# A change to a kernel

A Trainium2 kernel in raw Bass. Each change is traced through the code before it is run; then its result is given, and at the end why.

## The inputs

From the reference program:

~~~python
kernel_name = 'mk_flamingo_gated_d4_seqx_r8_b2ec23'
~~~

The reference program's inputs, by name, type and shape:

~~~text
x: float32 [16, 56, 256]
ctx_512: float32 [16, 1500, 64]
g_xattn: float32 [4]
g_ffn: float32 [4]
L0_xattn_Wq: float32 [256, 256]
L0_xattn_Wkv_expand: float32 [512, 64]
L0_xattn_Wout: float32 [256, 256]
L0_ffn_gate_w: float32 [64, 256]
L0_ffn_e_bias: float32 [64]
L0_ffn_w1: float32 [64, 128, 256]
L0_ffn_w2: float32 [64, 256, 128]
L0_ffn_shared_up_w: float32 [512, 256]
L0_ffn_shared_down_w: float32 [256, 512]
L1_xattn_Wq: float32 [2048, 256]
L1_xattn_w_kc_q: float32 [16, 128, 192]
L1_xattn_w_kc_kv: float32 [16, 128, 64]
L1_xattn_W_qr: float32 [16, 192, 64]
L1_xattn_W_kr: float32 [16, 64, 64]
L1_xattn_Wo: float32 [256, 2048]
L1_ffn_w_gate: float32 [1024, 256]
L1_ffn_w_up: float32 [1024, 256]
L1_ffn_w_down: float32 [256, 1024]
L1_ffn_ln_weight: float32 [1024]
L2_xattn_Wq: float32 [2048, 256]
L2_xattn_w_kc_q: float32 [16, 128, 192]
L2_xattn_w_kc_kv: float32 [16, 128, 64]
L2_xattn_W_qr: float32 [16, 192, 64]
L2_xattn_W_kr: float32 [16, 64, 64]
L2_xattn_Wo: float32 [256, 2048]
L2_ffn_gate_w: float32 [16, 256]
L2_ffn_w_gate: float32 [16, 176, 256]
L2_ffn_w_up: float32 [16, 176, 256]
L2_ffn_w_down: float32 [16, 256, 176]
L3_xattn_Wq: float32 [2048, 256]
L3_xattn_w_kc_q: float32 [16, 128, 192]
L3_xattn_w_kc_kv: float32 [16, 128, 64]
L3_xattn_W_qr: float32 [16, 192, 64]
L3_xattn_W_kr: float32 [16, 64, 64]
L3_xattn_Wo: float32 [256, 2048]
L3_ffn_rms_weight: float32 [256]
L3_ffn_router_w: float32 [256, 8]
L3_ffn_w_gate: float32 [8, 256, 128]
L3_ffn_w_up: float32 [8, 256, 128]
L3_ffn_w_down: float32 [8, 128, 256]
L3_ffn_sw_gate: float32 [256, 128]
L3_ffn_sw_up: float32 [256, 128]
L3_ffn_sw_down: float32 [128, 256]
~~~

## The kernel

This version passes the check below. Parts that the changes do not touch are left out, as marked.

~~~python
from itertools import count
import numpy as np
import concourse.bass as bass
from concourse import mybir
F32, F32R, BF16 = mybir.dt.float32, mybir.dt.float32r, mybir.dt.bfloat16
ALU = mybir.AluOpType
ACT = mybir.ActivationFunctionType
AX = mybir.AxisListType
P = 128
B, S, D = 16, 56, 256
T = B * S
NT = T // P
KD = D // P
HT = T // 2
L, DC = 1500, 64
NL, LP = 12, 125
H = 16
K1 = 128
DQ, DQH = 192, 96
# ... lines 20 to 22 left out
E3, TOP3 = 8, 2
NB0, NB2, NB3 = E0 + 4, E2 * I2 // P, E3 + 1
# ... lines 25 to 30 stand in the diff
    def __init__(self, nc, name, events, after=None):
        self.sem = after.sem if after else nc.alloc_semaphore(name)
        first = after.last if after else 0
        self.value = {k: first + n + 1 for n, k in enumerate(events)}
        self.last = first + len(self.value)
    def at(self, *event):
        return self.sem, self.value[event]
class Own:
    def __init__(self, nc, name):
        self.sem, self.value = nc.alloc_semaphore(name), 0
    def up(self):
        self.value += 1
        return self.sem, 1
    def now(self):
        return self.sem, self.value
# ... lines 46 to 53 left out
    def sem(self, *load):
        return self.sems[self.slot[load]]
    def at(self, *load):
        return self.sems[self.slot[load]], self.value[load]
class Memory:
    def __init__(self, nc):
        self.nc, self.at, self.end, self.n = nc, (nc.sbuf_base + 31) // 32 * 32, nc.sbuf_usable_end, 0
    def take(self, name, shape, dt):
        size = int(np.prod(shape[1:])) * (2 if dt == BF16 else 4)
        self.n += 1
        t = self.nc.alloc_sbuf_tensor_at(f"{name}_{self.n}", list(shape), dt, offset=self.at)
        self.at += (size + 31) // 32 * 32
        assert self.at <= self.end, (name, self.at, self.end)
        return t
# ... lines 68 to 71 left out
    return np.repeat(np.sin(angle), 2, axis=-1).astype(f), np.repeat(np.cos(angle), 2, axis=-1).astype(f)
def constants():
# ... lines 74 to 80 left out
    c["cos_k"] = cos.reshape(LP, NL * DC)
    c["sin_k"] = signed.reshape(LP, NL * DC)
    sin, cos = rope_tables(S, DQ)
# ... lines 84 to 104 stand in the diff
    c["sel3"] = (rows == np.arange(E3)[None, :]).astype(f)
    return c
# ... lines 107 to 129 left out
    order = [("fetch", n) for n in range(3)] + [("split", 0), ("split", 1)]
# ... lines 131 to 157 left out
def core_order(merged):
    units = [(j, c) for j in range(NT) for c in range(3)]
    makes = [("make", 0, mt, c) for c in range(2) for mt in range(H // 2)] if merged else []
    order = makes[:H // 2]
# ... lines 162 to 170 left out
    for b in range(B):
# ... lines 172 to 176 left out
        for phase, quota in enumerate(((2, 2, 2, 1),) * 3):
# ... lines 178 to 199 left out
            if phase == 2:
                order.append(("add", b, 9))
                if b > 0:
                    order.append(("div", b - 1))
# ... lines 204 to 212 stand in the diff
        for task, behind in (("hidden", 0), ("down", 4), ("turn", 3), ("in", -2), ("apply", 5), ("ynorm", 6), ("rms", 1),
                             ("quant", 2)):
            if 0 <= k - behind < NT and not (task == "in" and k + 2 < 2):
                order.append((task, k - behind))
        for _ in range(2):
# ... lines 218 to 224 left out
CORES, CORE0 = {n: core_order(n != 2) for n in (1, 2, 3)}, core0_order()
FFN = {0: expert_order(NB0, NB0 - E0, 8, context_order() + fold_order(1, 2), False),
# ... lines 227 to 229 left out
FFN1 = FFN1_FOLD[0] + bit_order(FFN1_FOLD[1:])
# ... lines 231 to 243 left out
        elif t[0] in ("fu", "fm", "fg", "fa", "cturn", "in", "ynorm"):
# ... lines 245 to 257 left out
def build(nc, io, out, steps=8):
    mem = Memory(nc)
    psum = nc.alloc_psum_tensor("psum", [P, 8, 512], F32)
    X = mem.take("X", [P, NT, D], F32)
# ... lines 262 to 264 left out
    ident = mem.take("ident", [P, P], F32)
    ones = mem.take("ones", [P, P], F32)
# ... lines 267 to 272 left out
    norm_at = mem.at
    Y = mem.take("Y", [P, NT, D], F32)
    norm_end = mem.at
# ... lines 276 to 285 left out
    def at(where):
        mem.at = where
# ... lines 288 to 294 left out
    assert mem.at <= w1_at
    at(base)
    Wo0 = mem.take("WoT", [16, H, D], F32)
# ... lines 298 to 303 stand in the diff
    K1t = [mem.take("K1", [P, L], F32R) for _ in range(3)]
    after_k1 = mem.at
# ... lines 306 to 313 left out
    turned = [mem.take("turned", [DQH, 2, HT], F32) for _ in range(4)]
    at(folded_at)
    Q1 = [mem.take("Q1", [P, T], F32R) for _ in range(2)]
    Q2 = [mem.take("Q2", [P, T], F32R) for _ in range(2)]
# ... lines 318 to 321 left out
    bd = mem.take("bd", [NT, T], F32)
    K2t = [mem.take("K2", [P, L], F32R) for _ in range(2)]
    NE = 8
    E = [mem.take("E", [P, T], F32) for _ in range(NE - 1)]
    RS = mem.take("RS", [P, HT], F32)
    mx = mem.take("mx", [P, 2, NT * 3], F32)
    nm = mem.take("nm", [P, 2, NT], F32)
    at(norm_at)
    SA = [mem.take("SA", [P, T], F32) for _ in range(2)]
    assert mem.at <= norm_end
    at(folded_at + 3 * 4 * T)
    E.append(mem.take("E", [P, T], F32))
    assert mem.at <= base
# ... lines 335 to 367 stand in the diff
    assert mem.at <= w1_at
    at(w1_at)
# ... lines 370 to 380 left out
        for _ in range(FOLD_BUFS[layer]):
# ... lines 382 to 399 left out
    for f in (0, 2, 3):
# ... lines 401 to 407 left out
        rows, wide = (P, E0) if f == 0 else (64, E2 * I2 if f == 2 else E3)
# ... lines 409 to 445 left out
        if f == 0:
            cos, sin = mem.take("cos_k", [P, NL * DC], F32), mem.take("sin_k", [P, NL * DC], F32)
            raw = [mem.take("ctx_raw", [P, NL, DC], F32) for _ in range(2)]
# ... lines 449 to 454 left out
    def done(order, *kinds):
        return [t[1:] for t in order if t[0] in kinds]
    tiles = range(NT)
    rounds = [(r, i) for r in range(8) for i in tiles]
    turns = [(r, i) for r in (0, 1, 2, 4, 5, 6, 8) for i in tiles]
    layers = (1, 2, 3)
# ... lines 461 to 464 left out
    once = [()]
    def per_core(*kinds):
        return [(n, *t[1:]) for n, t in cores if t[0] in kinds]
    def per_ffn(*kinds):
        return [(f, *t[1:]) for f, t in f_order if t[0] in kinds]
    def flag(name, events, after=None):
        return Flag(nc, name, events, after)
    met = count(1)
    meet = flag("stage_met", [])
    act_own, dve_own, pool_own = (Own(nc, n) for n in ("act_own", "dve_own", "pool_own"))
# ... lines 475 to 478 left out
    fg_made, g_set = flag("fg_made", done(folds, "fg")), flag("g_set", done(folds, "fg"))
    fm_made, mh_set, ml_set = (flag(n, fm0 + done(folds, "fm")) for n in ("fm_made", "mh_set", "ml_set"))
    fa_made, ah_set, al_set = (flag(n, fm0 + done(folds, "fa")) for n in ("fa_made", "ah_set", "al_set"))
    q_tiles = [(0, mt, c) for mt in range(H // 2) for c in range(2)]
# ... lines 483 to 507 stand in the diff
    valued = flag("", per_core("values"), valued0)
    o_divided = flag("o_divided", per_core("div"))
    out_tiles = [(n, i) for n in range(4) for i in tiles]
# ... lines 511 to 523 left out
    squared = flag("squared", [u for u in per_ffn("gate") if not SWIGLU[u[0]]])
    hh_set, hl_set, downed = (flag(n, per_ffn("gate")) for n in ("hh_set", "hl_set", "downed"))
# ... lines 526 to 547 stand in the diff
    bq_turn, terms_set, turned_set = (flag("", turn_units, x) for x in (gate_made, rms_in, rms_out))
    uq_made, uq_set = (flag("", [(i,) for i in range(H)], x) for x in (up_made, sg_set))
    sq_set, ms_set, rms_set = flag("", once, ss_set), flag("", once, c_set), flag("", once, turned_set)
    z_set = flag("", [(i,) for i in tiles], xq_set)
    def one(name, per=1, loads=((),), after=None):
        return Landed(nc, name, 1, [(0, x) for x in loads], per, after)
    ident_in, x_in, g_in = one("ident"), one("x"), one("vectors", 2)
    fold0_m, fold0_a = one("tables_a", 2), one("tables_b", 2)
    fold_loads = [(n, p) for n in layers for p in range(H // 2)]
    ring = lambda name, per, loads: Landed(nc, name, 2, [(p % FOLD_BUFS[n], (n, p)) for n, p in loads], per)
    fold_r, fold_m = ring("fold_r", 1, fold_loads), ring("fold_m", 2, fold_loads)
    fold_a = ring("fold_a", 2, [x for x in fold_loads if x[0] != 2])
# ... lines 560 to 572 stand in the diff
    ws_in = Landed(nc, "ws", 4, [(n % 4, (f, n)) for f, n in per_ffn("fetch")])
    x_stored = one("out")
    def upper_free(f, use):
        kind, key = use[0], use[1:]
# ... lines 577 to 586 left out
    for f, order in ((0, FFN[0]), (1, FFN1), (2, FFN[2]), (3, FFN[3])):
        uses = upper_uses(order, f)
        for m, use in enumerate(uses):
# ... lines 590 to 605 left out
    def tok(i):
        return slice(i * P, (i + 1) * P)
    half = [slice(c * HT, (c + 1) * HT) for c in range(2)]
# ... lines 609 to 616 left out
    def sp_fold(e, n, p):
        src = lambda name: io[f"a{n}_{name}"][:, 2 * p:2 * p + 2]
# ... lines 619 to 631 left out
        e.dma_start(buf["wv"][:, :, :], src("Wv")).then_inc(fold_m.sem(n, p), 16)
# ... lines 633 to 636 left out
        e.dma_start(buf["wq"][:, :, :], src("Wq")).then_inc(fold_a.sem(n, p), 16)
        e.dma_start(buf["wc"][:, :, :, :], src("WcT")).then_inc(fold_a.sem(n, p), 16)
    def sp_attention(e, n):
        if n > 0:
            sp_keys(e, n, 0)
            if n != 2:
                sp_keys2(e, n, 0)
# ... lines 644 to 657 stand in the diff
            if n == 2:
                sp_keys(e, n, 1)
# ... lines 660 to 665 left out
        if n == 1:
            for k, name in enumerate(("f1_gate", "f1_up", "f1_down")):
                e.dma_start(raws[k][:, :], io[name]).then_inc(wraw_in.sem(k), 16)
# ... lines 669 to 694 left out
                            io["ctx"][b].rearrange("(p j) d -> p (j d)", j=NL)).then_inc(raw_in.sem(b), 16)
# ... lines 696 to 702 left out
    def sp_bits(e):
        e.dma_start(lw[:, :], io["f1_ln"].rearrange("(a n) -> a n", a=1).broadcast_to([P, I1])).then_inc(ln_in.sem(), 16)
        begun = False
        for kind, *t in FFN1:
            if kind == "fload":
                sp_fold(e, *t)
            elif not begun:
                begun = True
                for g in range(4):
                    hs = slice(4 * g, 4 * g + 4)
                    e.dma_start(Wq2[g // 2][:, 4 * (g % 2):4 * (g % 2) + 4, :], io["a2_Wq"][:, hs, :]).then_inc(heads_in.sem(g), 16)
                    e.dma_start(Wc2[:, hs, :], io["a2_Wc"][:, hs, :]).then_inc(heads_in.sem(g), 16)
        stage_end(e, next(met))
    def sync_program(e):
        e.dma_start(ident[:, :], io["ident"]).then_inc(ident_in.sem(), 16)
        e.dma_start(X[:, :, :], io["x"].rearrange("b s d -> (b s) d").rearrange("(i p) d -> p i d", p=P)).then_inc(x_in.sem(), 16)
        e.dma_start(gates[:, 0:4], io["g_xattn"].rearrange("(a n) -> a n", a=1).broadcast_to([P, 4])).then_inc(g_in.sem(), 16)
        e.dma_start(gates[:, 4:8], io["g_ffn"].rearrange("(a n) -> a n", a=1).broadcast_to([P, 4])).then_inc(g_in.sem(), 16)
        e.dma_start(Wo0[:, :, :], io["a0_WoT"]).then_inc(fold0_m.sem(), 16)
# ... lines 722 to 727 stand in the diff
            if n == 1:
# ... lines 729 to 731 left out
        e.dma_start(out.rearrange("b s d -> (b s) d").rearrange("(i p) d -> p i d", p=P), X[:, :, :]).then_inc(x_stored.sem(), 16)
# ... lines 733 to 739 left out
        bank = upper(e, f, kind, n, p)
# ... lines 741 to 796 left out
    def make_queries(e, n, mt, c, bank):
        pairs = []
        for kd in range(KD):
            o = slice(mt * P, (mt + 1) * P)
# ... lines 801 to 812 stand in the diff
                e.wait_ge(*heads_in.at(h // 4))
# ... lines 814 to 819 left out
        def turn(u):
# ... lines 821 to 845 left out
        for u in range(2 * H + 2):
            if u < 2 * H:
                turn(u)
            if u % 4 < 2 and u // 4 * 2 + 2 + u % 4 < H:
# ... lines 850 to 928 stand in the diff
            e.wait_ge(small_free.sem, m - 1)
        return 6 + m % 2
    def pe_core(e, n):
# ... lines 932 to 934 left out
        for kind, b, *t in CORES[n]:
            if kind == "make":
                m = made.index((n, *t))
                if m >= 6:
                    e.wait_ge(*q_set.at(*made[m - 6]))
# ... lines 940 to 1008 left out
    def pe_experts(e, f):
# ... lines 1010 to 1024 left out
        for kind, *t in FFN[f]:
# ... lines 1026 to 1037 left out
            elif kind == "gate" and t[0] >= free:
# ... lines 1039 to 1044 left out
                if f == 0:
                    rows, pick_e = P, m["selr"][:, x:x + 1].broadcast_to([P, P])
                elif f == 2:
                    rows = 32 + E2
                    pick_e = m["selr"][0:rows, x * P:(x + 1) * P]
                else:
                    rows = 32 + E3
# ... lines 1052 to 1104 left out
    def pe_bits(e):
        for kind, *t in FFN1:
# ... lines 1107 to 1130 left out
            elif kind == "down":
                i, = t
                bank = upper(e, 1, kind, i)
                e.wait_ge(*hqt_set.at(i, 1))
                product(e, psum[:, bank, 0:D], [(HQ[:, k, tok(i)], Wd[:, k, :]) for k in range(I1 // P)]).then_inc(down_made.sem, 1)
# ... lines 1136 to 1139 left out
    def tensor_program(e):
# ... lines 1141 to 1143 left out
        for n in range(4):
            if n == 2:
# ... lines 1146 to 1152 stand in the diff
            else:
                pe_core(e, n)
# ... lines 1155 to 1166 left out
        bank = upper_bank[f, (kind, n, p)]
# ... lines 1168 to 1188 left out
    def act_setup(e):
        e.wait_ge(*g_in.at())
        e.activation(tanh_g[:, :], gates[:, :], ACT.Tanh).then_inc(tanh_set.sem, 1)
        for i in tiles:
            act_turn(e, 0, i, 4 + i % 4)
        for p in range(H // 2):
            e.wait_ge(*fm_made.at(0, p))
# ... lines 1196 to 1205 stand in the diff
            if h >= 4:
                q = h - 4
                e.wait_ge(*bq_turn.at(q // 2 * 4 + 2 + q % 2))
            e.activation(BH[h % 4][:, :, :].rearrange("p k q -> p (k q)"), psum[:, 0, 0:KD * DQ], ACT.Copy).then_inc(bh_set.sem, 1)
        head_weights(0)
        head_weights(1)
        for u in range(2 * H + 2):
            if u % 4 < 2 and u // 4 * 2 + 2 + u % 4 < H:
                head_weights(u // 4 * 2 + 2 + u % 4)
            if u >= 2 and u % 2 == 1:
                k = (u - 2) // 2
                e.wait_ge(*uq_made.at(k))
                e.activation(QR[:, k // 2, half[k % 2]], psum[:, 5 + k % 3, 0:HT], ACT.Copy).then_inc(uq_set.sem, 1)
    def query_parts(q1, q2, b, odd, copy, low_at=0):
        cols = slice(odd * HT, (odd + 1) * HT)
# ... lines 1221 to 1256 stand in the diff
        made = [t for t in q_tiles if t[0] == n]
        for kind, b, *t in CORES[n]:
            if kind == "make":
                mt, c = t
                e.wait_ge(*q_made.at(n, mt, c))
                e.activation(QR[:, mt, half[c]], psum[:, made.index((n, mt, c)) % 6, 0:HT], ACT.Copy).then_inc(q_set.sem, 1)
            elif kind == "queries" and t[0] < 4:
                k = t[0]
                if made and b < 2 and k == 0:
                    e.wait_ge(*q_set.at(n, H // 2 - 1, b))
                if k == 0 and b >= 3:
                    e.wait_ge(*scored.at(n, b - 3, NL - 1))
                raw, high, _ = query_parts(Q1n[b % 3], Q2n[b % 2], b, k // 2, k % 2)
# ... lines 1270 to 1364 left out
    def act_bits(e):
        for kind, *t in FFN1:
# ... lines 1367 to 1389 left out
            elif kind == "rms":
                i, = t
                e.wait_ge(*rms_out.at(i))
                e.activation(Hb[:, i, :], Hb[:, i, :], ACT.Copy, scale=rr[:, i:i + 1]).then_inc(rms_scaled.sem, 1)
# ... lines 1394 to 1397 left out
    def scalar_program(e):
# ... lines 1399 to 1401 left out
        for n in range(4):
            if n == 2:
# ... lines 1404 to 1410 stand in the diff
            else:
                act_core(e, n)
# ... lines 1413 to 1423 left out
    def pool_core(e, n):
        g = {k: i for i, k in enumerate(per_core("scores"))}
        sums, lows = [], False
        for kind, b, *t in CORES[n]:
            if kind == "queries" and t[0] >= 4:
                odd = t[0] - 4
# ... lines 1430 to 1437 left out
                raw, high, low = query_parts(Q1n[b % 3], Q2n[b % 2], b, odd, odd, DC)
                e.tensor_tensor(low, raw, high.bitcast(F32), ALU.subtract).then_inc(*(pool_own.up() if odd == 0 else (q2_set.sem, 1)))
                lows = (n, b, 5)
            elif kind == "scores" and t[0] in ADDED:
# ... lines 1442 to 1450 left out
                else:
                    e.wait_ge(*sum_set.at(n, b, ADDED[ADDED.index(k) - 1]))
# ... lines 1453 to 1455 left out
                else:
                    e.wait_ge(*exp_set.at(n, b, k))
                e.tensor_tensor(SA[b % 2][0:LP, :], a[0:LP, :], x[0:LP, :], ALU.add).then_inc(sum_set.sem, 1)
# ... lines 1459 to 1471 stand in the diff
            e.tensor_tensor(CL[i % 3][:, :, :], QR[:, :, tok(i)], CH[i % 3][:, :, :].bitcast(F32), ALU.subtract).then_inc(cl_set.sem, 1)
        parts(0)
# ... lines 1474 to 1521 left out
    def gpsimd_program(e):
# ... lines 1523 to 1527 left out
        for n in range(4):
            if n == 2:
                for u in range(2 * H):
                    e.wait_ge(*terms_set.at(u))
                    if u >= 4:
                        e.wait_ge(*uq_made.at((u - 4) // 2))
# ... lines 1534 to 1540 stand in the diff
            else:
                pool_core(e, n)
# ... lines 1543 to 1550 left out
    def dve_stats(e, r, i):
        e.bn_stats(stats[:, i, :], X[:, i, :]).then_inc(*dve_own.up())
# ... lines 1553 to 1600 left out
                head_weights(u // 4 * 2 + 2 + u % 4)
    def block_diagonal(e, o, src, mask):
# ... lines 1603 to 1673 stand in the diff
        for k in K2t:
# ... lines 1675 to 1679 left out
        e.wait_ge(*bd_in.at(n))
        for kind, b, *t in CORES[n]:
            use = (n, kind, b, *t)
            if use in small_at:
                bank = 6 + small_at[use] % 2
                e.wait_ge(*small_made.at(*use))
# ... lines 1686 to 1688 left out
            elif kind == "max_total":
                e.wait_ge(*small_free.at(n, "max", b, NT - 1, 2))
                e.tensor_reduce(nm[:, b % 2, :], mx[:, b % 2, :].rearrange("p (j c) -> p j c", c=3), AX.X, ALU.max,
                                negate=True).then_inc(nm_set.sem, 1)
# ... lines 1693 to 1717 left out
    def quantise(e, raw, scale, low, high, o, signal=None):
# ... lines 1719 to 1768 left out
    def spread(x, n):
        return x[:, :].unsqueeze(2).broadcast_to([P, NT, n])
    def dve_gates(e, f):
        m = ffn[f]
        n, low = {0: (E0, E0), 2: (E2, 32), 3: (E3, 32)}[f]
# ... lines 1774 to 1806 left out
            e.tensor_scalar(m["low"][:, :, :], gm[:, :, :], 1.0, 1e30, ALU.subtract, ALU.mult).then_inc(*dve_own.up())
# ... lines 1808 to 1969 left out
    def dve_bits(e):
# ... lines 1971 to 1981 left out
        for kind, *t in FFN1:
# ... lines 1983 to 2006 left out
            elif kind == "quant":
                i, = t
                one = slice(i, i + 1)
# ... lines 2010 to 2018 left out
                e.tensor_scalar(cd[:, one], cd[:, one], tanh_g[:, 5:6], None, ALU.mult).then_inc(*dve_own.up())
                e.wait_ge(*dve_own.now())
                quantise(e, Hb[:, i, :], sh[:, one], -128.0, 127.0, Hb[:, i, :], (hq_set.sem, 1))
            elif kind == "fm":
                dve_fold_m(e, *t, upper_bank[1, (kind, *t)])
    def vector_program(e):
        met = count(1)
        dve_setup(e)
        stage_end(e, next(met))
# ... lines 2028 to 2035 stand in the diff
                dve_core(e, n)
# ... lines 2037 to 2050 left out
def layouts(i):
# ... lines 2052 to 2072 left out
    up = np.concatenate([chunks(i["L0_ffn_shared_up_w"]), chunks(i["L0_ffn_w1"].reshape(-1, D))])
# ... lines 2074 to 2081 left out
    rows = lambda w: c(w.reshape(-1, P, w.shape[-1]).transpose(1, 0, 2))
# ... lines 2083 to 2095 left out
def program(nc, arrays, steps=8):
    io = {k: nc.dram_tensor("in_" + k, v.shape, F32, kind="ExternalInput").ap() for k, v in arrays.items()}
# ... lines 2098 to 2107 left out
~~~

## The check

Each version is built for the chip and then run in the instruction-level simulator with its race detector on. The run must end, and the outputs must be finite and agree with the reference within bounds. A version can fail by a data race, a semaphore race, a deadlock, NaN or inf, wrong values, a read of memory that it has not written, or a refusal by the build. The simulator fills memory that was never written with NaN and refuses most reads of bytes that still belong to an earlier tile.

## Change 1, to the kernel above

~~~diff
--- before.py
+++ after.py
@@ -25,6 +25,7 @@
 BIG = 3.0e38
 ROUND = 1.5 * 2.0 ** 23
 CW = L // 3
+QT = 2 * S
 PAIRED = {3: (2, 3), 9: (8, 9)}
 ADDED = (1, 3, 4, 5, 6, 7, 9, 10, 11)
 class Flag:
@@ -84,21 +85,14 @@
     halves = [cos[:, :DQH], sin[:, :DQH], cos[:, DQH:], sin[:, DQH:]]
     c["rope_q"] = np.stack([x.T for x in halves], 1).astype(f)
     late = np.where(np.arange(S)[None, :] > np.arange(S)[:, None], f(-1e30), f(0))
-    s_of_q = (np.arange(NT * P) % S).reshape(NT, P).T
-    c["mask_q"] = late[s_of_q].reshape(P, NT * S).astype(f)
-    c["mask_k"] = np.tile(late.T, (1, H // 2)).astype(f)
+    c["mask_t"] = np.tile(late, (2, 8)).astype(f)
     bd = np.zeros((64, NT, P), f)
     bd[np.arange(NT), np.arange(NT)] = bd[32 + np.arange(NT), np.arange(NT)] = 1
     c["blockdiag"] = bd
     bd = np.zeros((64, NT, P), f)
-    pick = np.zeros((64, P), f)
     for n in range(2 * NT):
         bd[[n, 32 + n], n // 2] = 1
-        pick[[n, 32 + n], n % 2 * DC:(n % 2 + 1) * DC] = 1
-    c["blockdiag2"], c["pick2"] = bd, pick
-    ones = np.zeros((P, P), f)
-    ones[0:S, 0] = ones[DC:DC + S, 1] = 1
-    c["ones2"] = ones
+    c["blockdiag2"] = bd
     c["sel0"] = (np.arange(P)[:, None] % E0 == np.arange(E0)[None, :]).astype(f)
     rows = np.arange(64)[:, None] % 32
     c["sel2"] = (rows == np.arange(E2 * I2)[None, :] // I2).astype(f)
@@ -204,9 +198,12 @@
     order += [("values", B - 1, NL - 1)]
     return order + [("total", B - 1), ("div", B - 1)]
 def core0_order():
-    stages = ("queries", "max", "spread", "scores", "values", "recip", "div")
-    return [(stages[n], step - n) for step in range(B // 2 + len(stages) - 1)
-            for n in reversed(range(len(stages))) if 0 <= step - n < B // 2]
+    order = [("scores", 0), ("scores", 1)]
+    for p in range(B // 2):
+        order += [("turn", p), ("values", p)]
+        if p + 2 < B // 2:
+            order.append(("scores", p + 2))
+    return order
 def bit_order(fold):
     order, fold = [("in", 0), ("in", 1)], list(fold)
     for k in range(NT + 6):
@@ -298,6 +295,7 @@
     Wv0 = mem.take("Wv", [16, H, DC], F32)
     Wq0 = mem.take("Wq", [16, H, D], F32)
     Wk0 = mem.take("Wk", [16, H, DC], F32)
+    fold0_end = mem.at
     at(base)
     QR = mem.take("QR", [P, H // 2, T], F32)
     top = mem.at
@@ -335,33 +333,18 @@
     at(yh_at)
     SB = [mem.take("SB", [P, T], F32) for _ in range(2)]
     at(top)
-    Q10 = [*Q1, *(mem.take("Q1", [P, T], F32R) for _ in range(4))]
-    Q20 = [*Q2, *(mem.take("Q2", [P, T], F32R) for _ in range(4))]
-    bd0 = mem.take("bd", [64, T], F32)
-    RT0 = mem.take("RT", [64, P], F32R)
-    RD0 = mem.take("RD", [64, T], F32R)
-    K10 = mem.take("K1", [P, B // 2, 3, DC], F32R)
-    K20 = mem.take("K2", [P, B // 2, 3, DC], F32R)
-    mkf = mem.take("mask_k", [S, HT], F32)
-    mq = mem.take("mask_q_bf", [P, NT * S], BF16)
-    mk = mem.take("mask_k_bf", [S, HT], BF16)
+    Q0 = mem.take("Q0", [P, B, H // 2, S], F32)
+    EQ = [mem.take("EQ", [QT, 2, 8, DC], F32) for _ in range(3)]
+    ET = [mem.take("ET", [P, T], F32) for _ in range(2)]
+    nm0, sum0, rden0 = ([mem.take(n, [QT, 2, 8], F32) for _ in range(3)] for n in ("nm0", "sum0", "rden0"))
+    V0_at = mem.at
+    V0 = mem.take("V0", [S, B, DC], F32)
+    K0 = mem.take("K0", [P, B, S], F32)
+    V2 = mem.take("V2", [P, B // 2, P], F32)
+    mtf = mem.take("mask_t", [QT, HT], F32)
+    mt0 = mem.take("mask_t_bf", [QT, HT], BF16)
     ident_b = mem.take("ident_bf", [P, P], BF16)
-    ident2 = mem.take("ident2_bf", [S, P], BF16)
-    O10 = [mem.take("O1", [P, T], F32) for _ in range(2)]
-    nm0 = [mem.take("nm", [P, NT], F32) for _ in range(4)]
-    V2 = mem.take("V2", [P, B // 2, P], F32)
-    ones2 = mem.take("ones2", [P, P], F32)
-    pick = mem.take("pick", [64, P], F32)
-    pick_r = mem.take("pick_r", [64, P], F32R)
-    rden2 = mem.take("rden2", [P, 2 * NT], F32)
-    bd2 = mem.take("bd2", [64, T], F32)
-    at(norm_at)
-    E00 = [mem.take("E", [P, T], F32) for _ in range(2)]
-    assert mem.at <= norm_end
-    at(norm_at)
-    V0 = mem.take("V0", [S, B, DC], F32)
-    mqf = mem.take("mask_q", [P, NT * S], F32)
-    assert mem.at <= norm_end
+    assert min(V0_at, mem.at) >= fold0_end
     at(top)
     CH = [mem.take("CH", [P, H // 2, P], F32R) for _ in range(3)]
     CL = [mem.take("CL", [P, H // 2, P], F32R) for _ in range(3)]
@@ -483,25 +466,21 @@
     q_tiles += [(n, *t[2:]) for n in (1, 3) for t in CORES[n] if t[0] == "make"]
     q_made, q_set = flag("q_made", q_tiles), flag("q_set", q_tiles)
     pairs0 = done(CORE0, "scores")
-    both = lambda kind: [(2 * p + k,) for p, in done(CORE0, kind) for k in range(2)]
-    halves = [(p, c) for p, in pairs0 for c in range(2)]
+    halves = [(p, odd) for p, in pairs0 for odd in range(2)]
     constant = flag("constants_set", once)
     tanh_set = flag("tanh_set", once)
-    k0_turned, k0_hi, k0_set = (flag("k0_" + n, [(c,) for c in range(2)]) for n in ("turned", "hi", "set"))
     v2_set = flag("v2_set", once, constant)
-    q10_set, q20_set = (flag(n, both("queries")) for n in ("q1_set", "q2_low_set"))
-    max_made, nm0_set = flag("max_made", both("max")), flag("nm_set", both("max"))
-    spread_made, spread_set = flag("spread_made", both("spread")), flag("spread_set", both("spread"))
-    scored0, exp0_set = flag("scored", halves), flag("exp_set", halves)
-    valued0, o10_set = flag("valued", halves), flag("o_copied", halves)
-    summed0, rden0_set = flag("summed", pairs0), flag("rden_set", pairs0)
-    rden0_turned, rt0_set, rd0_set = (flag(n, pairs0) for n in ("rden_turned", "rt_set", "rd_set"))
-    spread_rden, divided0 = flag("spread_rden", halves), flag("divided", halves)
+    mask0_set = flag("mask0_set", once)
+    k0_turned, k0_low, k0_set = (flag("k0_" + n, [(c,) for c in range(2)]) for n in ("turned", "low", "set"))
+    scored0, sub0_set, exp0_set = flag("scored", pairs0), flag("sub_set", halves), flag("exp_set", halves)
+    rden0_set, norm0_set = flag("rden_set", halves), flag("norm_set", halves)
+    et_made, et_set, valued0 = (flag(n, halves) for n in ("et_made", "et_set", "valued"))
+    out0_low, out0_high = flag("out0_low", halves), flag("out0_high", halves)
     small_uses = [(n, *t) for n, t in cores if t[0] in ("max", "max_spread", "total")]
     small_made, small_free = flag("small_made", small_uses), flag("small_free", small_uses)
-    q1_set = flag("", [e for e in per_core("queries") if e[2] == 3], q10_set)
+    q1_set = flag("", [e for e in per_core("queries") if e[2] == 3], et_set)
     q2_set = flag("q2_set", [e for e in per_core("queries") if e[2] == 5])
-    nm_set = flag("", per_core("max_total"), nm0_set)
+    nm_set = flag("", per_core("max_total"), sub0_set)
     scored, exp_set = flag("", per_core("scores"), scored0), flag("", per_core("scores"), exp0_set)
     pair_set = flag("pair_set", per_core("add"))
     sum_set = flag("sum_set", [e for e in per_core("scores") if e[2] in ADDED])
@@ -526,22 +505,22 @@
     ot_set = flag("ot_set", per_ffn("back"))
     back_groups = [(*k, g) for k in per_ffn("back") for g in range(2)]
     ot_turned, x_back = flag("ot_turned", back_groups), flag("x_back", back_groups)
-    mask_set, pos_made, pos_free = flag("", once, v2_set), flag("", once, k0_turned), flag("", once, k0_set)
-    rot_set, cos_set = flag("", done(FFN[0], "crot"), q20_set), flag("", done(FFN[0], "crot"), spread_set)
+    mask_set, pos_made, pos_free = flag("", once, v2_set), flag("pos_made", once), flag("", once, k0_set)
+    rot_set, cos_set = flag("", done(FFN[0], "crot"), norm0_set), flag("", done(FFN[0], "crot"), mask0_set)
     v_set = flag("", done(FFN[0], "cadd"), rden0_set)
-    v_turned, kh_set, kl_set = (flag("", done(FFN[0], "cturn"), x) for x in (summed0, tanh_set, rt0_set))
+    v_turned, kh_set, kl_set = (flag("", done(FFN[0], "cturn"), x) for x in (et_made, tanh_set, out0_high))
     part_set, part_summed = flag("", once, mask_set), flag("", once, pos_made)
-    x_turned, xq_set, xqt_set = (flag("", done(FFN1, "in"), x) for x in (max_made, pos_free, k0_hi))
+    x_turned, xq_set, xqt_set = (flag("", done(FFN1, "in"), x) for x in (k0_turned, pos_free, k0_low))
     c_set = flag("", once, part_set)
     hidden = done(FFN1, "hidden")
-    gate_made, up_made, sg_set, h_set = (flag("", hidden, x) for x in (spread_made, v_turned, kh_set, cos_set))
+    gate_made, up_made, sg_set, h_set = (flag("", hidden, x) for x in (flag("gate_made", []), v_turned, kh_set, cos_set))
     ss_set = flag("squares_summed", hidden)
     rms_in, rms_out = flag("", done(FFN1, "rms"), v_set), flag("", done(FFN1, "rms"), rot_set)
     rms_scaled, hw_set = flag("rms_scaled", done(FFN1, "rms")), flag("weighted", done(FFN1, "rms"))
     hq_set = flag("", done(FFN1, "quant"), kl_set)
     h_turns = [(i, a) for i, in done(FFN1, "turn") for a in range(2)]
-    h_turned, hqt_set = flag("", h_turns, rden0_turned), flag("hqt_set", h_turns)
-    down_made, x_down = flag("", done(FFN1, "down"), spread_rden), flag("", done(FFN1, "down"), divided0)
+    h_turned, hqt_set = flag("h_turned", h_turns), flag("hqt_set", h_turns)
+    down_made, x_down = flag("down_made", done(FFN1, "down")), flag("x_down", done(FFN1, "down"))
     heads = [(h,) for h in range(H)]
     turn_units = [(u,) for u in range(2 * H)]
     bq_made, bh_set, bl_set = (flag("", heads, x) for x in (x_turned, xqt_set, h_set))
@@ -560,13 +539,13 @@
     k1_in = Landed(nc, "k1_", 3, [(b % 3, (n, b)) for n in layers for b in range(B)])
     raw_in = Landed(nc, "raw", 2, [(b % 2, (b,)) for b in range(B)])
     kt_out = Landed(nc, "kt_out", 2, [(b % 2, (b,)) for b in range(B)])
-    v0_in, masks_in = one("", after=g_in), one("", 5, after=fold0_m)
+    v0_in, masks_in = one("v0"), one("mask_t")
     eb_in, tri_in, rope_k_in = one("", after=v0_in), one("", after=masks_in), one("", 2, after=fold0_a)
     ln_in = one("", after=eb_in)
     rope_q_in = one("", after=ln_in)
     rms_in_w = one("", after=rope_q_in)
     k2_in = Landed(nc, "k2_", 2, [(b % 2, (n, b)) for n in layers for b in range(B)])
-    bd_in = one("bd", 1, [(n,) for n in range(4)])
+    bd_in = one("bd", 1, [(n,) for n in layers])
     wraw_in = Landed(nc, "wraw", 3, [(k, (k,)) for k in range(3)])
     heads_in = Landed(nc, "heads", 4, [(g, (g,)) for g in range(4)], 2)
     gate_in, sel_in = one("gate_w", 1, [(f,) for f in experts]), one("sel", 1, [(f,) for f in experts])
@@ -644,14 +623,9 @@
                 sp_keys(e, n, 1)
         if n == 2:
             e.dma_start(rope[:, :, :], io["rope_q"]).then_inc(rope_q_in.sem(), 16)
-        if n in (0, 2):
+        if n == 2:
             stage_end(e, next(met))
-        if n == 0:
-            e.dma_start(bd0[:, :], io["blockdiag"]).then_inc(bd_in.sem(0), 16)
-            e.dma_start(V0[:, :, :], io["ctx"][:, 0:S, :].rearrange("b l d -> l b d")).then_inc(v0_in.sem(), 16)
-            for tile, name in ((mqf, "mask_q"), (ones2, "ones2"), (bd2, "blockdiag2"), (pick, "pick2"), (mkf, "mask_k")):
-                e.dma_start(tile[:, :], io[name]).then_inc(masks_in.sem(), 16)
-        else:
+        if n > 0:
             if n == 2:
                 sp_keys2(e, n, 0)
             e.dma_start(bd[:, :], io["blockdiag"][0:NT]).then_inc(bd_in.sem(n), 16)
@@ -722,6 +696,8 @@
         e.dma_start(Wv0[:, :, :], io["a0_Wv"]).then_inc(fold0_m.sem(), 16)
         e.dma_start(Wq0[:, :, :], io["a0_Wq"]).then_inc(fold0_a.sem(), 16)
         e.dma_start(Wk0[:, :, :], io["a0_Wk"]).then_inc(fold0_a.sem(), 16)
+        e.dma_start(V0[:, :, :], io["ctx"][:, 0:S, :].rearrange("b l d -> l b d")).then_inc(v0_in.sem(), 16)
+        e.dma_start(mtf[:, :], io["mask_t"]).then_inc(masks_in.sem(), 16)
         stage_end(e, next(met))
         for n in range(4):
             sp_attention(e, n)
@@ -801,12 +777,20 @@
             pairs += split_pairs(AH[:, kd, o], AL[:, kd, o], YH[:, kd, half[c]], YL[:, kd, half[c]])
         product(e, psum[:, bank, 0:HT], pairs).then_inc(q_made.sem, 1)
     def pe_queries(e):
+        e.wait_ge(*v0_in.at())
+        for c in range(2):
+            for b in range(8 * c, 8 * c + 8):
+                t = e.transpose(psum[0:DC, c, (b % 8) * S:(b % 8 + 1) * S], V0[:, b, :], ident[0:S, 0:S])
+            t.then_inc(k0_turned.sem, 1)
         for mt in range(H // 2):
             for c in range(2):
                 m = mt * 2 + c
+                if m in (6, 7):
+                    e.wait_ge(*k0_low.at(m - 6))
+                    e.wait_ge(*k0_set.at(m - 6))
                 if m >= 8:
                     e.wait_ge(*q_set.at(0, mt - 4, c))
-                make_queries(e, 0, mt, c, m % 8)
+                make_queries(e, 0, mt, c, (m + 2) % 8)
     def pe_rope_queries(e):
         def head_weights(h):
             if h % 4 == 0:
@@ -850,79 +834,41 @@
                 head_weights(u // 4 * 2 + 2 + u % 4)
             if u >= 2 and u % 2 == 1:
                 to_keys(u - 2)
-    uses0 = []
-    for kind, p in CORE0:
-        uses0 += {"max": [(kind, 2 * p), (kind, 2 * p + 1)], "spread": [(kind, 2 * p), (kind, 2 * p + 1)],
-                  "scores": [(kind, p, 0), (kind, p, 1)], "values": [(kind, p, 0), (kind, p, 1), ("sums", p)],
-                  "recip": [(kind, p)], "div": [(kind, p, 0), (kind, p, 1)]}.get(kind, [])
-    bank0 = {u: (3 + m) % 8 for m, u in enumerate(uses0)}
-    freed0 = {"max": nm0_set, "spread": spread_set, "scores": exp0_set, "values": o10_set, "sums": rden0_set,
-              "recip": rt0_set, "div": divided0}
-    def claim0(e, *use):
-        m = uses0.index(use)
-        if m >= 8:
-            kind, *key = uses0[m - 8]
-            e.wait_ge(*freed0[kind].at(*key))
-        return bank0[use]
-    def keys_of(K, rows, b):
-        return K[0:rows, b // 2, b % 2:b % 2 + 2, :].rearrange("p a n -> p (a n)")
     def pe_core0(e):
-        e.wait_ge(*v0_in.at())
-        for c in range(2):
-            for b in range(8 * c, 8 * c + 8):
-                t = e.transpose(psum[0:DC, c, (b % 8) * S:(b % 8 + 1) * S], V0[:, b, :], ident[0:S, 0:S])
-            t.then_inc(k0_turned.sem, 1)
+        e.wait_ge(*q_set.at(0, H // 2 - 1, 1))
+        e.wait_ge(*v2_set.at())
+        e.wait_ge(*mask0_set.at())
         for kind, p in CORE0:
-            if kind == "max":
-                for b in (2 * p, 2 * p + 1):
-                    bank = claim0(e, "max", b)
-                    if b == 0:
-                        e.wait_ge(*k0_set.at(1))
-                        e.wait_ge(*v2_set.at())
-                    e.wait_ge(*q10_set.at(b))
-                    e.matmul(psum[:, bank, 0:NT * S], ident_b[:, :], mq[:, :], start=True, stop=False, skip_group_check=True)
-                    for j in tiles:
-                        t = e.matmul(psum[:, bank, j * S:(j + 1) * S], Q10[b % 6][:, tok(j)], K10[:, b // 2, b % 2 * 2, 0:S],
-                                     start=False, stop=j == NT - 1, skip_group_check=True)
-                    t.then_inc(max_made.sem, 1)
-            elif kind == "spread":
-                for b in (2 * p, 2 * p + 1):
-                    bank = claim0(e, "spread", b)
-                    e.wait_ge(*nm0_set.at(b))
-                    e.transpose(psum[0:NT, bank, 0:P], nm0[b % 4][:, :], ident[:, :]).then_inc(spread_made.sem, 1)
-            elif kind == "scores":
-                e.wait_ge(*q20_set.at(2 * p + 1))
-                e.wait_ge(*spread_set.at(2 * p + 1))
-                for c in range(2):
-                    bank = claim0(e, "scores", p, c)
-                    e.matmul(psum[0:P, bank, 0:HT], ident2[:, 0:P], mk[:, :], start=True, stop=False, skip_group_check=True)
-                    for b in (2 * p, 2 * p + 1):
-                        e.matmul(psum[:, bank, 0:HT], keys_of(K10, P, b), Q10[b % 6][:, half[c]], start=False, stop=False,
-                                 skip_group_check=True)
-                    for r, b in enumerate((2 * p, 2 * p + 1)):
-                        t = e.matmul(psum[:, bank, 0:HT], keys_of(K20, DC + NT, b), Q20[b % 6][0:DC + NT, half[c]], start=False,
-                                     stop=r == 1, skip_group_check=True)
-                    t.then_inc(scored0.sem, 1)
-            elif kind == "values":
-                e.wait_ge(*exp0_set.at(p, 1))
-                for c in range(2):
-                    bank = claim0(e, "values", p, c)
-                    e.matmul(psum[:, bank, 0:HT], V2[0:P, p, :], E00[p % 2][0:P, half[c]], start=True,
-                             stop=True).then_inc(valued0.sem, 1)
-                bank = claim0(e, "sums", p)
-                for j in tiles:
-                    t = e.matmul(psum[:, bank, 2 * j:2 * j + P], E00[p % 2][0:P, tok(j)], ones2[0:P, :], start=True, stop=True)
-                t.then_inc(summed0.sem, 1)
-            elif kind == "recip":
-                bank = claim0(e, "recip", p)
-                e.wait_ge(*rden0_set.at(p))
-                e.transpose(psum[0:2 * NT, bank, 0:P], rden2[:, :], ident[:, :]).then_inc(rden0_turned.sem, 1)
-            elif kind == "div":
-                e.wait_ge(*rd0_set.at(p))
-                for c in range(2):
-                    bank = claim0(e, "div", p, c)
-                    e.matmul(psum[:, bank, 0:HT], pick_r[0:32 + 2 * NT, :], RD0[0:32 + 2 * NT, half[c]], start=True,
-                             stop=True).then_inc(spread_rden.sem, 1)
+            if kind == "scores":
+                for odd in range(2):
+                    bank = 2 * (p % 2) + odd
+                    if p >= 2:
+                        e.wait_ge(*sub0_set.at(p - 2, odd))
+                    e.matmul(psum[0:QT, bank, 0:HT], ident_b[0:QT, 0:QT], mt0[:, :], start=True, stop=False, skip_group_check=True)
+                for t in range(4):
+                    for k in range(2):
+                        for odd in range(2):
+                            bank, b, o = 2 * (p % 2) + odd, 2 * p + k, (2 * t + k) * S
+                            rows = slice(odd * DC, (odd + 1) * DC)
+                            i = e.matmul(psum[0:QT, bank, o:o + S], Q0[rows, b, 2 * t:2 * t + 2, :].rearrange("p m s -> p (m s)"), K0[rows, b, :],
+                                         start=False, stop=(t, k) == (3, 1), skip_group_check=True)
+                i.then_inc(scored0.sem, 1)
+            elif kind == "turn":
+                for odd in range(2):
+                    e.wait_ge(*norm0_set.at(p, odd))
+                    if p >= 1:
+                        e.wait_ge(*et_set.at(p - 1, odd))
+                    for t in range(4):
+                        i = e.transpose(psum[:, 4 + odd, t * QT:(t + 1) * QT],
+                                        EQ[p % 3][:, odd, 2 * t:2 * t + 2, :].rearrange("p b l -> p (b l)"), ident[0:QT, 0:QT])
+                    i.then_inc(et_made.sem, 1)
+            else:
+                for odd in range(2):
+                    e.wait_ge(*et_set.at(p, odd))
+                    if p >= 1:
+                        e.wait_ge(*out0_low.at(p - 1, odd))
+                        e.wait_ge(*out0_high.at(p - 1, odd))
+                    e.matmul(psum[:, 6 + odd, 0:HT], V2[:, p, :], ET[p % 2][:, half[odd]], start=True, stop=True).then_inc(valued0.sem, 1)
     def small(e, n, *use):
         m = small_at[n, *use]
         if m >= 2:
@@ -1146,7 +1092,7 @@
                 pe_rope_queries(e)
             elif n == 0:
                 pe_queries(e)
-            if n in (0, 2):
+            if n == 2:
                 stage_end(e, next(met))
             if n == 0:
                 pe_core0(e)
@@ -1196,10 +1142,14 @@
             e.activation(MH[:, p, :], psum[:, p % 2, 0:D], ACT.Copy).then_inc(mh_set.sem, 1)
             act_folded(e, 0, p, 2 + p % 2, 0.25)
     def act_queries(e):
+        for c in range(2):
+            e.wait_ge(*k0_turned.at(c))
+            e.activation(K0[0:DC, 8 * c:8 * c + 8, :].rearrange("p b s -> p (b s)"), psum[0:DC, c, 0:HT], ACT.Copy).then_inc(k0_low.sem, 1)
         for mt in range(H // 2):
             for c in range(2):
                 e.wait_ge(*q_made.at(0, mt, c))
-                e.activation(QR[:, mt, half[c]], psum[:, (mt * 2 + c) % 8, 0:HT], ACT.Copy).then_inc(q_set.sem, 1)
+                e.activation(Q0[:, 8 * c:8 * c + 8, mt, :], psum[:, (mt * 2 + c + 2) % 8, 0:HT].rearrange("p (b s) -> p b s", s=S),
+                             ACT.Copy).then_inc(q_set.sem, 1)
     def act_rope_queries(e):
         def head_weights(h):
             e.wait_ge(*bq_made.at(h))
@@ -1221,36 +1171,28 @@
         raw = QR[odd * DC:(odd + 1) * DC, :, b * S:(b + 1) * S]
         high = q1[copy * DC:(copy + 1) * DC, cols].rearrange("p (m s) -> p m s", s=S)
         return raw, high, q2[low_at:low_at + DC, cols].rearrange("p (m s) -> p m s", s=S)
+    def scores_of(p, odd):
+        return EQ[p % 3][:, odd, :, 0:S]
+    def out0(p, odd, k):
+        b = 2 * p + k
+        return (QR[odd * DC:(odd + 1) * DC, :, b * S:(b + 1) * S],
+                psum[k * DC:(k + 1) * DC, 6 + odd, 0:HT].rearrange("p (m s) -> p m s", s=S))
     def act_core0(e):
-        e.wait_ge(*v2_set.at())
-        for c in range(2):
-            n = slice(4 * c, 4 * c + 4)
-            src = psum[0:DC, c, 0:HT].rearrange("p (a r s) -> p a r s", r=2, s=S)
-            e.wait_ge(*k0_turned.at(c))
-            e.activation(K10[0:DC, n, 0:3:2, 0:S], src, ACT.Copy)
-            e.activation(K20[0:DC, n, 0:3:2, 0:S], src, ACT.Copy).then_inc(k0_hi.sem, 1)
         for kind, p in CORE0:
-            if kind == "queries":
-                for b in (2 * p, 2 * p + 1):
-                    if p >= 3:
-                        e.wait_ge(*scored0.at(p - 3, 1))
-                    for odd in range(2):
-                        for copy in range(2):
-                            raw, high, _ = query_parts(Q10[b % 6], Q20[b % 6], b, odd, copy)
-                            i = e.activation(high, raw, ACT.Copy)
-                    i.then_inc(q10_set.sem, 1)
-            elif kind == "scores":
-                for c in range(2):
-                    e.wait_ge(*scored0.at(p, c))
-                    if p >= 2 and c == 0:
-                        e.wait_ge(*summed0.at(p - 2))
-                    e.activation(E00[p % 2][0:P, half[c]], psum[0:P, bank0["scores", p, c], 0:HT], ACT.Exp).then_inc(exp0_set.sem, 1)
-            elif kind == "values":
-                for c in range(2):
-                    e.wait_ge(*valued0.at(p, c))
-                    if p >= 2 and c == 0:
-                        e.wait_ge(*divided0.at(p - 2, 1))
-                    e.activation(O10[p % 2][:, half[c]], psum[:, bank0["values", p, c], 0:HT], ACT.Copy).then_inc(o10_set.sem, 1)
+            if kind == "scores":
+                for odd in range(2):
+                    e.wait_ge(*sub0_set.at(p, odd))
+                    e.activation(scores_of(p, odd), scores_of(p, odd), ACT.Exp).then_inc(exp0_set.sem, 1)
+            elif kind == "turn":
+                for odd in range(2):
+                    e.wait_ge(*et_made.at(p, odd))
+                    if p >= 2:
+                        e.wait_ge(*valued0.at(p - 2, odd))
+                    e.activation(ET[p % 2][:, half[odd]], psum[:, 4 + odd, 0:HT], ACT.Copy).then_inc(et_set.sem, 1)
+            else:
+                for odd in range(2):
+                    e.wait_ge(*valued0.at(p, odd))
+                    e.activation(*out0(p, odd, 0), ACT.Copy).then_inc(out0_low.sem, 1)
     def act_core(e, n):
         g = {k: i for i, k in enumerate(per_core("scores"))}
         ks = list(g)
@@ -1404,7 +1346,7 @@
                 act_rope_queries(e)
             elif n == 0:
                 act_queries(e)
-            if n in (0, 2):
+            if n == 2:
                 stage_end(e, next(met))
             if n == 0:
                 act_core0(e)
@@ -1459,13 +1401,11 @@
                 sums.append((n, b, k))
     def pool_core0(e):
         for kind, p in CORE0:
-            if kind == "queries":
-                for b in (2 * p, 2 * p + 1):
-                    e.wait_ge(*q10_set.at(b))
-                    for odd in range(2):
-                        raw, high, low = query_parts(Q10[b % 6], Q20[b % 6], b, odd, odd)
-                        i = e.tensor_tensor(low, raw, high.bitcast(F32), ALU.subtract)
-                    i.then_inc(q20_set.sem, 1)
+            if kind == "scores":
+                for odd in range(2):
+                    e.wait_ge(*rden0_set.at(p, odd))
+                    e.tensor_tensor(scores_of(p, odd), scores_of(p, odd), rden0[p % 3][:, odd, :].unsqueeze(2).broadcast_to([QT, 8, S]),
+                                    ALU.mult).then_inc(norm0_set.sem, 1)
     def pool_project(e, n):
         def parts(i):
             e.wait_ge(*ch_set.at(n, i))
@@ -1534,7 +1474,7 @@
                     tm, tu = terms[u % 2], turned[u % 4]
                     e.tensor_tensor(tu[:, 0, :], tm[:, 0, :], tm[:, 1, :], ALU.subtract)
                     e.tensor_tensor(tu[:, 1, :], tm[:, 2, :], tm[:, 3, :], ALU.add).then_inc(turned_set.sem, 1)
-            if n in (0, 2):
+            if n == 2:
                 stage_end(e, next(met))
             if n == 0:
                 pool_core0(e)
@@ -1603,71 +1543,45 @@
         rows = o.shape[0]
         return e.tensor_tensor(o.rearrange("p (j q) -> p j q", q=P), src.unsqueeze(1).broadcast_to([rows, NT, P]),
                                mask.rearrange("p (j q) -> p j q", q=P), ALU.mult)
-    def dve_core0(e):
-        e.memset(RT0[:, :].bitcast(F32), 0.0)
-        e.memset(K10[:, :, :, :].bitcast(F32), 0.0)
-        e.memset(K20[:, :, :, :].bitcast(F32), 0.0)
+    def dve_queries(e):
         e.memset(V2[:, :, :], 0.0)
-        e.memset(ident2[:, :], 0.0).then_inc(*dve_own.up())
+        for t in EQ:
+            e.memset(t[:, :, :, :], 0.0)
+        e.tensor_copy(ident_b[:, :], ident[:, :]).then_inc(*dve_own.up())
         e.wait_ge(*dve_own.now())
-        e.memset(K20[DC:DC + NT, :, 0:3:2, 0:S].bitcast(F32), 1.0)
         e.wait_ge(*v0_in.at())
         for k in range(2):
-            e.tensor_copy(V2[k * DC:k * DC + S, :, k * DC:(k + 1) * DC], V0[:, k:B:2, :])
-            e.tensor_copy(ident2[:, k * DC:k * DC + S], ident[0:S, 0:S])
-        e.tensor_copy(ident_b[:, :], ident[:, :])
+            i = e.tensor_copy(V2[k * DC:k * DC + S, :, k * DC:(k + 1) * DC], V0[:, k:B:2, :])
+        i.then_inc(v2_set.sem, 1)
         e.wait_ge(*masks_in.at())
-        e.tensor_copy(pick_r[:, :], pick[:, :])
-        e.tensor_copy(mq[:, :], mqf[:, :])
-        e.tensor_copy(mk[:, :], mkf[:, :]).then_inc(v2_set.sem, 1)
-        e.wait_ge(*bd_in.at(0))
+        e.tensor_copy(mt0[:, :], mtf[:, :]).then_inc(mask0_set.sem, 1)
         for c in range(2):
-            n = slice(4 * c, 4 * c + 4)
-            src = psum[0:DC, c, 0:HT].rearrange("p (a r s) -> p a r s", r=2, s=S)
-            e.wait_ge(*k0_hi.at(c))
-            e.tensor_tensor(K10[DC:P, n, 0:3:2, 0:S], src, K10[0:DC, n, 0:3:2, 0:S].bitcast(F32), ALU.subtract).then_inc(k0_set.sem, 1)
+            e.wait_ge(*k0_turned.at(c))
+            e.tensor_copy(K0[DC:P, 8 * c:8 * c + 8, :].rearrange("p b s -> p (b s)"), psum[0:DC, c, 0:HT]).then_inc(k0_set.sem, 1)
+    def dve_core0(e):
+        def spread_q(x):
+            return x.unsqueeze(2).broadcast_to([QT, 8, S])
         for kind, p in CORE0:
-            if kind == "max":
-                for b in (2 * p, 2 * p + 1):
-                    e.wait_ge(*max_made.at(b))
-                    if b >= 4:
-                        e.wait_ge(*spread_made.at(b - 4))
-                    e.tensor_reduce(nm0[b % 4][:, :], psum[:, bank0["max", b], 0:NT * S].rearrange("p (j l) -> p j l", l=S),
-                                    AX.X, ALU.max, negate=True).then_inc(nm0_set.sem, 1)
-            elif kind == "spread":
-                for b in (2 * p, 2 * p + 1):
-                    e.wait_ge(*spread_made.at(b))
+            if kind == "scores":
+                for odd in range(2):
+                    src = psum[0:QT, 2 * (p % 2) + odd, 0:HT].rearrange("p (n l) -> p n l", l=S)
+                    e.wait_ge(*scored0.at(p))
+                    e.tensor_reduce(nm0[p % 3][:, odd, :], src, AX.X, ALU.max, negate=True).then_inc(*dve_own.up())
                     if p >= 3:
-                        e.wait_ge(*scored0.at(p - 3, 1))
-                    block_diagonal(e, Q20[b % 6][DC:DC + NT, :], psum[0:NT, bank0["spread", b], 0:P],
-                                   bd0[0:NT, :]).then_inc(spread_set.sem, 1)
+                        e.wait_ge(*et_made.at(p - 3, odd))
+                    e.wait_ge(*dve_own.now())
+                    e.tensor_tensor(scores_of(p, odd), src, spread_q(nm0[p % 3][:, odd, :]), ALU.add).then_inc(sub0_set.sem, 1)
+                for odd in range(2):
+                    e.wait_ge(*exp0_set.at(p, odd))
+                    e.tensor_reduce(sum0[p % 3][:, odd, :], scores_of(p, odd), AX.X, ALU.add).then_inc(*dve_own.up())
+                    e.wait_ge(*dve_own.now())
+                    if p >= 3:
+                        e.wait_ge(*norm0_set.at(p - 3, odd))
+                    e.reciprocal(rden0[p % 3][:, odd, :], sum0[p % 3][:, odd, :]).then_inc(rden0_set.sem, 1)
             elif kind == "values":
-                e.wait_ge(*summed0.at(p))
-                if p > 0:
-                    e.wait_ge(*rden0_turned.at(p - 1))
-                e.reciprocal(rden2[:, :], psum[:, bank0["sums", p], 0:2 * NT]).then_inc(rden0_set.sem, 1)
-            elif kind == "recip":
-                rows, src = 2 * NT, psum[0:2 * NT, bank0["recip", p], 0:P]
-                e.wait_ge(*rden0_turned.at(p))
-                if p > 0:
-                    e.wait_ge(*rd0_set.at(p - 1))
-                e.tensor_copy(RT0[0:rows, :], src).then_inc(*dve_own.up())
-                e.wait_ge(*dve_own.now())
-                e.tensor_tensor(RT0[32:32 + rows, :], src, RT0[0:rows, :].bitcast(F32), ALU.subtract).then_inc(rt0_set.sem, 1)
-                e.wait_ge(*rt0_set.at(p))
-                if p > 0:
-                    e.wait_ge(*spread_rden.at(p - 1, 1))
-                block_diagonal(e, RD0[0:32 + rows, :], RT0[0:32 + rows, :].bitcast(F32), bd2[0:32 + rows, :]).then_inc(rd0_set.sem, 1)
-            elif kind == "div":
-                for c in range(2):
-                    e.wait_ge(*spread_rden.at(p, c))
-                    e.wait_ge(*o10_set.at(p, c))
-                    for k in range(2):
-                        b, rows = 2 * p + k, slice(k * DC, (k + 1) * DC)
-                        i = e.tensor_tensor(QR[c * DC:(c + 1) * DC, :, b * S:(b + 1) * S],
-                                            O10[p % 2][rows, half[c]].rearrange("p (m s) -> p m s", s=S),
-                                            psum[rows, bank0["div", p, c], 0:HT].rearrange("p (m s) -> p m s", s=S), ALU.mult)
-                    i.then_inc(divided0.sem, 1)
+                for odd in range(2):
+                    e.wait_ge(*valued0.at(p, odd))
+                    e.tensor_copy(*out0(p, odd, 1)).then_inc(out0_high.sem, 1)
     def dve_core(e, n):
         g = {k: i for i, k in enumerate(per_core("scores"))}
         e.memset(Q2n[0][0:DC, :].bitcast(F32), 0.0)
@@ -2028,8 +1942,9 @@
         for n in range(4):
             if n == 2:
                 dve_rope_queries(e)
-            if n in (0, 2):
                 stage_end(e, next(met))
+            elif n == 0:
+                dve_queries(e)
             if n == 0:
                 dve_core0(e)
             else:
~~~

### Trace

1. Hunks, in diff order.
- `QT = 2 * S` = 112. `mask_t` replaces `mask_q`/`mask_k`; `pick2` and `ones2` go.
- `core0_order` becomes scores/turn/values.
- Memory: `fold0_end`; new `Q0`, `EQ`×3, `ET`×2, `nm0`/`sum0`/`rden0`×3, `V0`, `K0`, `V2`, `mtf`, `mt0`, `ident_b` from `top`.
- Flags for core 0 are replaced, and later `after=` chains are rehung. `v0_in` and `masks_in` get their own semaphores; `bd_in` covers layers 1 to 3.
- SP: the V0 and mask loads move before the first stage end, and the n == 0 stage end goes on all five engines.
- PE: K0 transposes move into `pe_queries`, banks become (m+2)%8, and core 0 is new on banks 0-3, 4-5 and 6-7.
- ACT, Pool and DVE: new core 0 bodies, plus `dve_queries`.

2. Space. From `top`: Q0 16·8·56·4 = 28672, EQ 3·4096 = 12288, ET 7168, nine small tiles of 64 = 576, V0 4096, K0 3584, V2 4096, mask 1792, bf16 mask 896, ident 256. The sum is 63424 bytes. The removed list adds to about 69216, so the new layout reaches less far.

3. Can the early load of `V0` and `mtf` land on the fold weights? Wo0, Wv0, Wq0 and Wk0 take 16384+4096+16384+4096 = 40960 from base. QR takes 28672, so V0 starts at base+28672+48704 = base+77376. `assert min(V0_at, mem.at) >= fold0_end` holds. Other setup tiles, if any lie that high, are in left-out lines.

4. Stage count. SP, PE, ACT and Pool change `if n in (0, 2)` to `if n == 2`. DVE puts `stage_end` inside the n == 2 arm and runs `dve_queries` in `elif n == 0`. All five drop exactly one, so `met` stays equal.

5. What did the removed barrier protect? Old Q10 and Q20 reused Q1 and Q2 at `folded_at`, and E00 and V0 reused `norm_at`. The new tiles lie above `top`, and QR is not written until `out0`, when the Wo0 region at base is already past the setup stage. Q0 is complete before the scores: PE waits `q_set.at(0, H // 2 - 1, 1)`, the last of 16 in-order ACT copies.

6. Banks in `pe_queries`. K0 transposes use banks 0 and 1. m = 0..5 use banks 2..7. m = 6, 7 use banks 0, 1 after both `k0_low.at(m - 6)` and `k0_set.at(m - 6)`. m = 8 uses bank 2 after q_set(0,0,0), which was m = 0 on bank 2. m = 15 uses bank 1 after m = 7. ACT reads the same (mt*2+c+2)%8.

7. K0 has two readers. ACT: `e.wait_ge(*k0_turned.at(c))`, then reads `psum[0:DC, c, 0:HT]`. DVE: the same wait, then reads the same rows and bank. The old code ordered DVE behind `k0_hi`, a wait that is gone. Can the two reads overlap? No semaphore orders them. The Trainium skill's PSUM page says that two engines on one bank and quadrant collide, reads against reads included. DVE first clears V2 (1024 elements) and three EQ tiles (1024 each), over 4000 element cycles, then copies V2 and the mask. ACT waits only for V0 and eight transposes per half, then takes two copies of 448 elements. That distance is likely but not enforced. Neither access writes, so the values are harmless and an ordinary access-order race needs a write. This stays a risk if the detector applies the bank rule to two reads.

8. Scores. Mask: row m·56+s, column l, `np.tile(late, (2, 8))`, late = -1e30 where l > s. Stationary Q0[rows, b, 2t:2t+2, :] has 112 contiguous columns; the moving K0[rows, b, :] has 56. Output offset (2t+k)·56 runs 0..392, ending at 448. Both operands start at partition odd·64. The mask matmul with start=True covers all 448 columns before the adds, with one such group per bank. The increment on the last matmul (odd = 1) covers bank odd = 0 too, since matmuls complete in order.

9. DVE for p = 0: wait scored0(0), reduce into nm0, wait for its own increment, add into EQ, sub0; ACT Exp after sub0; DVE sum after exp0; reciprocal after its own wait; Pool multiply after rden0; PE turn after norm0. For p = 3, EQ[0] waits `et_made.at(0, odd)` and rden0[0] waits `norm0_set.at(0, odd)`. Score banks at p = 2 wait sub0(0, odd), which follows the max on DVE. The add takes one PSUM input and one SBUF, and Pool touches only SBUF.

10. Turn. EQ[:, odd, 2t:2t+2, :] is [112, 128], and pad columns 56..63 are zero from the memset. Output [128, 112] at t·112 ends at 448. ET row k·64+l meets V2 row k·64+l, whose pad rows are zero and whose off blocks are zero. Result row k·64+d, column (2t+m)·56+s, matches `out0`'s "p (m s)" into QR rows odd·64 for token block 2p+k. The layout is right.

11. Reuse at p = 1 and p = 7. Banks 4+odd wait et_set(p-1). ET[p%2] waits valued0(p-2) from p = 2. Banks 6+odd wait both out0_low and out0_high of p-1. ACT reads rows 0-63 and DVE rows 64-127 there, different quadrants of one bank, which the skill allows.

12. Deadlock check: every engine walks scores 0, 1, turn 0, values 0, scores 2. PE's turn 0 needs norm0(0) from Pool, which needs DVE scores 0 only. DVE values 0 needs valued0(0), which PE issues before its scores 2. At the end: turn 7, values 7. No cycle appears.

13. Initial writes: ident_b and V2 precede v2_set, mt0 precedes mask0_set, and PE waits both. The EQ memset is closed by DVE's own wait, and V2 is filled only after it.

14. Semaphore chains. Each base is used once: k0_turned→x_turned, k0_low→xqt, k0_set→pos_free, mask0→cos_set, norm0→rot_set, rden0→v_set, et_made→v_turned, et_set→q1_set, sub0→nm_set, out0_high→kl_set. Increment counts match: 8 for scored0, 16 per `halves` flag, 2 per K0 flag. Twenty names give way to twenty-one, one more semaphore; the total cannot be formed from the printed lines.

15. Weighing. Data layout, slot reuse and ordering close. The riskiest new access is the double read of banks 0 and 1 for K0: later PE writes are closed by the k0_low and k0_set waits at m = 6, 7, but the two reads are mutually unordered. A detector strict on read pairs would report a bank conflict first. The forecast is a pass, with that as the main doubt.

Verdict before the run: it passes the check (chance of passing: 66 in 100).

### Result

The version failed with a data race.

~~~text
PsumBankConflict: PSUM bank conflict (core 0): DVE READ(psum) and the earlier Activation READ(psum) both use PSUM bank 0, partitions 0-31, and nothing orders them: the earlier instruction is Activation instruction #25 and engine DVE is only synchronized with Activation instructions through #24.
Prior Instruction I-15526 : ACT Activation wait:S[k0_turned]>=1 out=[dt.float32@K0_86_134_set:[[896, 64], [1, 448]]] in=[dt.float32@psum_set:[[4096, 64], [1, 448]], 0, 1, 0] func=ActivationFunctionType.Copy  update:S[k0_low]++1
Current Instruction I-20447 : DVE TensorCopy wait:S[k0_turned]>=1 out=[dt.float32@K0_86_134_set+57344:[[896, 64], [1, 448]]] in=[dt.float32@psum_set:[[4096, 64], [1, 448]]]  update:S[k0_set]++1
~~~

## Trying a fix

Step 7 found this fault. For c = 0, Activation #25, the K0 copy behind `k0_turned`>=1, and the DVE TensorCopy behind the same wait both read bank 0, partitions 0-31; c = 1 repeats it on bank 1. DVE needs `k0_low`, which already implies `k0_turned`.

~~~diff
--- before.py
+++ after.py
@@ -1557,5 +1557,5 @@
         e.tensor_copy(mt0[:, :], mtf[:, :]).then_inc(mask0_set.sem, 1)
         for c in range(2):
-            e.wait_ge(*k0_turned.at(c))
+            e.wait_ge(*k0_low.at(c))
             e.tensor_copy(K0[DC:P, 8 * c:8 * c + 8, :].rearrange("p b s -> p (b s)"), psum[0:DC, c, 0:HT]).then_inc(k0_set.sem, 1)
     def dve_core0(e):
~~~

`k0_low` rises when ACT's copy completes, so DVE's read follows it in both halves. ACT needs only PE's transposes, so no cycle forms, and no count or byte changes. In `out0` the engines read different quadrants. What remains is a fault this early stop hid: the new tiles share addresses from `top` with later stages, and the rehung chains rest partly on left-out lines. A pass is more likely than not. Chance of passing: 72 in 100.

The patched version passed the check.

The pass confirms the cure: both halves are now ordered ACT first, then DVE, for the whole run. It gives up the overlap of the two K0 copies, which the bank rule forbids anyway, and no part of the change. No other printed place needs mending, and no second fault appeared in the run. The patched version was not run on a chip, and the address reuse from `top` that the forecast names rests partly on left-out lines.

## Why change 1 failed

The deciding rule is on the Trainium skill's PSUM page: two engines on one bank and quadrant collide, reads against reads included. Before the change, `e.wait_ge(*k0_hi.at(c))` put DVE's read behind both ACT reads of the half. The page reports mostly wrong data for colliding readers and status 1004. DVE's memsets make overlap for c = 0 unlikely, but nothing forbids it.

The trace in hindsight. Step 7 found the pair, the missing `k0_hi` wait and the page's rule, then argued them away: "Neither access writes, so the values are harmless and an ordinary access-order race needs a write." The same page says that colliding readers mostly get wrong data, so the first half is false, and the second half does not apply to a bank conflict. A distance that was "likely but not enforced" was allowed to count, although a check for ordering asks for a semaphore path.

Step 15 forecasts a pass while calling these reads "mutually unordered". Its sentence "Data layout, slot reuse and ordering close" is false for ordering, since this pair was still open. Step 11 applied the same rule properly, with quadrants kept apart, and the patched version left those lines alone.

To carry over. When a change lets two engines access one PSUM bank and quadrant, even if both only read, look for a semaphore path between the two accesses themselves; a shared wait on the producer, or a long run of work before one of them, is no order.
